# Set-up and first graph layer reworked: warm-up matmuls, bias columns through GpSimd, and normalisation, split and transposes of h interleaved with the adjacency loop

A Trainium2 kernel in raw Bass, reviewed for correctness before it was run.

## The reference

~~~python
import numpy as np
import jax
import jax.numpy as jnp
def _softmax(x, axis=-1):
    return jax.nn.softmax(x, axis=axis)
def _gelu(x):
    return jax.nn.gelu(x, approximate=True)
def _silu(x):
    return jax.nn.silu(x)
def _sigmoid(x):
    return jax.nn.sigmoid(x)
def _layernorm(x, axis=-1, eps=1e-05):
    m = jnp.mean(x, axis=axis, keepdims=True)
    v = jnp.var(x, axis=axis, keepdims=True)
    return (x - m) / jnp.sqrt(v + eps)
def _scatter_add(tgt, idx, src, axis=0):
    return tgt.at[idx].add(src)
def _segment_sum(src, seg, n):
    return jax.ops.segment_sum(src, seg, n)
kernel_name = 'mk_adj_preln_d2_adj_r2_8ea906'
def setup_inputs(seed: int=0):
    np.random.seed(seed)
    _w = jnp.asarray
    def _rec_inputs():
        import jax
        import jax.numpy as jnp
        _gk = jax.random.key(seed)
        x = -0.0002928 + 1 * jax.random.normal(jax.random.fold_in(_gk, 1), (2048, 256), jnp.float32)
        _w = (1.0 + jnp.arange(2048, dtype=jnp.float32)) ** (-0.5)
        _w = _w / _w.mean()
        _pij = jnp.clip(0.00195312 * _w[:, None] * _w[None, :], 0.0, 1.0)
        _a = jax.random.uniform(jax.random.fold_in(_gk, 2), (2048, 2048)) < _pij
        adj = _a.astype(jnp.int32)
        return (x, adj)
    x, adj = _rec_inputs()
    def _L0_gnn_setup():
        import jax, jax.numpy as jnp
        import numpy as np
        N, D_IN, D_OUT = (4096, 256, 256)
        key = jax.random.key(seed)
        ks = jax.random.split(key, 8)
        scale_in = 1.0 / np.sqrt(D_IN)
        scale_cat = 1.0 / np.sqrt(2 * D_OUT)
        return {'x': jax.random.normal(ks[0], (N, D_IN), dtype=jnp.float32), 'adj': jax.random.randint(ks[1], (N, N), 0, 2, dtype=jnp.int32), 'W_self': jax.random.uniform(ks[2], (D_IN, D_OUT), jnp.float32, -scale_in, scale_in), 'b_self': jax.random.uniform(ks[3], (D_OUT,), jnp.float32, -scale_in, scale_in), 'W_nb': jax.random.uniform(ks[4], (D_IN, D_OUT), jnp.float32, -scale_in, scale_in), 'b_nb': jax.random.uniform(ks[5], (D_OUT,), jnp.float32, -scale_in, scale_in), 'W_comb': jax.random.uniform(ks[6], (2 * D_OUT, D_OUT), jnp.float32, -scale_cat, scale_cat), 'b_comb': jax.random.uniform(ks[7], (D_OUT,), jnp.float32, -scale_cat, scale_cat)}
    _L0_gnn_all = _L0_gnn_setup()
    _L0_gnn_in = {k: v for k, v in _L0_gnn_all.items() if k in ('W_self', 'b_self', 'W_nb', 'b_nb', 'W_comb', 'b_comb')}
    del _L0_gnn_all
    def _L1_gnn_setup():
        import jax, jax.numpy as jnp
        import numpy as np
        N = 2048
        STATE_DIM = 256
        OUTPUT_DIM = 256
        N_STEPS = 5
        W_STD = 0.02
        def _lin_params(key, out_dim, in_dim):
            W = jax.random.normal(key, (out_dim, in_dim), dtype=jnp.float32) * W_STD
            b = jnp.zeros((out_dim,), dtype=jnp.float32)
            return (W, b)
        key = jax.random.key(seed)
        ks = jax.random.split(key, 10)
        prop_state = jax.random.normal(ks[0], (N, STATE_DIM), dtype=jnp.float32)
        A = jax.random.randint(ks[1], (N, N), 0, 2, dtype=jnp.int64)
        in_W, in_b = _lin_params(ks[2], STATE_DIM, STATE_DIM)
        out_W, out_b = _lin_params(ks[3], STATE_DIM, STATE_DIM)
        r_W, r_b = _lin_params(ks[4], STATE_DIM, 3 * STATE_DIM)
        z_W, z_b = _lin_params(ks[5], STATE_DIM, 3 * STATE_DIM)
        h_W, h_b = _lin_params(ks[6], STATE_DIM, 3 * STATE_DIM)
        o1_W, o1_b = _lin_params(ks[7], STATE_DIM, STATE_DIM)
        o2_W, o2_b = _lin_params(ks[8], OUTPUT_DIM, STATE_DIM)
        return {'prop_state': prop_state, 'A': A, 'in_W': in_W, 'in_b': in_b, 'out_W': out_W, 'out_b': out_b, 'r_W': r_W, 'r_b': r_b, 'z_W': z_W, 'z_b': z_b, 'h_W': h_W, 'h_b': h_b, 'o1_W': o1_W, 'o1_b': o1_b, 'o2_W': o2_W, 'o2_b': o2_b}
    _L1_gnn_all = _L1_gnn_setup()
    _L1_gnn_in = {k: v for k, v in _L1_gnn_all.items() if k in ('in_W', 'in_b', 'out_W', 'out_b', 'r_W', 'r_b', 'z_W', 'z_b', 'h_W', 'h_b', 'o1_W', 'o1_b', 'o2_W', 'o2_b')}
    del _L1_gnn_all
    return {'x': x, 'adj': adj, 'L0_gnn_W_self': _L0_gnn_in['W_self'], 'L0_gnn_b_self': _L0_gnn_in['b_self'], 'L0_gnn_W_nb': _L0_gnn_in['W_nb'], 'L0_gnn_b_nb': _L0_gnn_in['b_nb'], 'L0_gnn_W_comb': _L0_gnn_in['W_comb'], 'L0_gnn_b_comb': _L0_gnn_in['b_comb'], 'L1_gnn_in_W': _L1_gnn_in['in_W'], 'L1_gnn_in_b': _L1_gnn_in['in_b'], 'L1_gnn_out_W': _L1_gnn_in['out_W'], 'L1_gnn_out_b': _L1_gnn_in['out_b'], 'L1_gnn_r_W': _L1_gnn_in['r_W'], 'L1_gnn_r_b': _L1_gnn_in['r_b'], 'L1_gnn_z_W': _L1_gnn_in['z_W'], 'L1_gnn_z_b': _L1_gnn_in['z_b'], 'L1_gnn_h_W': _L1_gnn_in['h_W'], 'L1_gnn_h_b': _L1_gnn_in['h_b'], 'L1_gnn_o1_W': _L1_gnn_in['o1_W'], 'L1_gnn_o1_b': _L1_gnn_in['o1_b'], 'L1_gnn_o2_W': _L1_gnn_in['o2_W'], 'L1_gnn_o2_b': _L1_gnn_in['o2_b']}
def reference(x, adj, L0_gnn_W_self, L0_gnn_b_self, L0_gnn_W_nb, L0_gnn_b_nb, L0_gnn_W_comb, L0_gnn_b_comb, L1_gnn_in_W, L1_gnn_in_b, L1_gnn_out_W, L1_gnn_out_b, L1_gnn_r_W, L1_gnn_r_b, L1_gnn_z_W, L1_gnn_z_b, L1_gnn_h_W, L1_gnn_h_b, L1_gnn_o1_W, L1_gnn_o1_b, L1_gnn_o2_W, L1_gnn_o2_b):
    import jax
    import jax.numpy as jnp
    def _L0_gnn_ref(x, adj, W_self, b_self, W_nb, b_nb, W_comb, b_comb):
        import jax, jax.numpy as jnp
        import numpy as np
        N, D_IN, D_OUT = (4096, 256, 256)
        mask = (adj > 0).astype(x.dtype)
        deg = jnp.sum(mask, axis=1, keepdims=True)
        agg = mask @ x / jnp.maximum(deg, 1.0)
        self_f = x @ W_self + b_self
        nb_f = agg @ W_nb + b_nb
        combined = jnp.concatenate([self_f, nb_f], axis=-1)
        out = combined @ W_comb + b_comb
        return jax.nn.relu(out)
    def _L1_gnn_ref(prop_state, A, in_W, in_b, out_W, out_b, r_W, r_b, z_W, z_b, h_W, h_b, o1_W, o1_b, o2_W, o2_b):
        import jax, jax.numpy as jnp
        import numpy as np
        N = 2048
        STATE_DIM = 256
        OUTPUT_DIM = 256
        N_STEPS = 5
        W_STD = 0.02
        def _lin_params(key, out_dim, in_dim):
            W = jax.random.normal(key, (out_dim, in_dim), dtype=jnp.float32) * W_STD
            b = jnp.zeros((out_dim,), dtype=jnp.float32)
            return (W, b)
        Af = A.astype(prop_state.dtype)
        AfT = Af.T
        state = prop_state
        for _ in range(N_STEPS):
            s_in = state @ in_W.T + in_b
            s_out = state @ out_W.T + out_b
            a_in = Af @ s_in
            a_out = AfT @ s_out
            a = jnp.concatenate([a_in, a_out, state], axis=-1)
            r = jax.nn.sigmoid(a @ r_W.T + r_b)
            z = jax.nn.sigmoid(a @ z_W.T + z_b)
            joined = jnp.concatenate([a_in, a_out, r * state], axis=-1)
            h_hat = jnp.tanh(joined @ h_W.T + h_b)
            state = (1.0 - z) * state + z * h_hat
        out = jnp.tanh(state @ o1_W.T + o1_b) @ o2_W.T + o2_b
        return out
    h = jnp.maximum(_layernorm(x, axis=-1), 0.0)
    x = x + _L0_gnn_ref(h, adj, L0_gnn_W_self, L0_gnn_b_self, L0_gnn_W_nb, L0_gnn_b_nb, L0_gnn_W_comb, L0_gnn_b_comb)
    h = jnp.maximum(_layernorm(x, axis=-1), 0.0)
    x = x + _L1_gnn_ref(h, adj, L1_gnn_in_W, L1_gnn_in_b, L1_gnn_out_W, L1_gnn_out_b, L1_gnn_r_W, L1_gnn_r_b, L1_gnn_z_W, L1_gnn_z_b, L1_gnn_h_W, L1_gnn_h_b, L1_gnn_o1_W, L1_gnn_o1_b, L1_gnn_o2_W, L1_gnn_o2_b)
    return x
_drawn_inputs = setup_inputs
def setup_inputs(seed=0):
    import zlib
    import numpy as np
    out = dict(_drawn_inputs(seed))
    spreads = {'L1_gnn_in_b': (0.0, 0.479),
     'L1_gnn_out_b': (0.0, 0.464),
     'L1_gnn_r_b': (0.0, 0.8),
     'L1_gnn_z_b': (0.0, 0.8),
     'L1_gnn_h_b': (0.0, 0.781),
     'L1_gnn_o1_b': (0.0, 0.1),
     'L1_gnn_o2_b': (0.0, 0.1)}
    factors = {'L0_gnn_b_self': 6.031,
     'L0_gnn_b_nb': 5.329,
     'L0_gnn_b_comb': 3.171,
     'L1_gnn_in_W': 4.72,
     'L1_gnn_out_W': 4.379,
     'L1_gnn_r_W': 8.0,
     'L1_gnn_z_W': 8.0}
    for name, (base, spread) in spreads.items():
        noise = np.random.default_rng([zlib.crc32(name.encode()), seed]).standard_normal(out[name].shape)
        drawn = base * np.exp(spread * noise) if base else spread * noise
        out[name] = jnp.asarray(drawn.astype(out[name].dtype))
    for name, factor in factors.items():
        out[name] = (out[name] * factor).astype(out[name].dtype)
    return out
~~~

## The kernel before

This version passed the check below.

Parts that the change does not touch are left out, as marked.

~~~python
import concourse.bass as bass
from concourse import mybir
from contextlib import ExitStack
FP32 = mybir.dt.float32
FP16 = mybir.dt.float16
BF16 = mybir.dt.bfloat16
INT32 = mybir.dt.int32
ALU = mybir.AluOpType
ACT = mybir.ActivationFunctionType
P = 128
N = 2048
D = 256
NT = N // P
FT = D // P
NB = 4
BN = N // NB
BT = BN // P
GATES = 3 * D
KG = 6
STEPS = 5
HALF = NT // 2
M1, M2, M3, M4, M5, M6, M7 = range(7)
PLAIN = (M1, M6, M5, M2, M7, M3, M4)
EARLY = (M1, M2, M6, M5, M7, M3, M4)
LOADS = (M1, M6, M5, M2, M7, M3, M4)
SLOTS = 6
PARTS, AT_U2, AT_U3 = 9, 3, 9
ORDER = (0, 2, 1, 3)
LEAVES = ("L11", "L22", "L12", "L21")
SCALE = 2.0 ** 11
EPS = 1e-5
RING = 3
LEAD = 3
C_ID, C_ONE, C_END = 0, P, 2 * P
STAGE_AT = [8, 13, 14]
H2_BANKS = [6, 6, 6, 4]
H2_AT = 12
def graph_net(nc, x, adj, w_in, w_out, wg_t, w0_t, w_comb, w_o, cols, b_comb, o2_b, consts, out):
    ctx = ExitStack()
    with ctx:
        def sb(name, shape, dt):
            return ctx.enter_context(nc.sbuf_tensor(name, shape, dt))
        def sem(name):
            return ctx.enter_context(nc.semaphore(name))
        fused_d = nc.dram_tensor("fused_d", [P, 4, GATES], FP32, kind="Internal").ap()
        x1_d = nc.dram_tensor("x1_d", [P, NT, D], FP32, kind="Internal").ap()
        quad_d = nc.dram_tensor("quad_d", [2, 2, 7, P, HALF, BN], FP16, kind="Internal").ap()
        KB = 1024
# ... lines 49 to 53 left out
        A = at("A", 0, [P, NB, NT, BN], FP16)
        AT = at("AT", 64 * KB, [P, NB, NT, BN], FP16)
        SN = at("SN", 128 * KB, [P, NT, 2, D], FP16)
        work = at("work", 144 * KB, [P, 16384], mybir.dt.uint8)
        WG = at("WG", 160 * KB, [P, KG, GATES], FP32)
        ST = at("ST", 178 * KB, [P, FT, N], FP32)
        H = at("H", 194 * KB, [P, FT, BN], FP32)
        DR = at("DR", 198 * KB, [P, N], FP16)
# ... lines 62 to 65 left out
        LF = at("LF", 32 * KB, [P, 7, HALF, 2, P], FP16)
# ... lines 67 to 76 left out
        XS = at("XS", 152 * KB, [P, 4, BN], FP32)
        x1o = at("x1o", 64 * KB, [P, NT, D], FP32)
        res = at("res", 80 * KB, [P, NT, D], FP32)
        TT = at("TT", 0, [P, 2, 2, BN], FP32)
# ... lines 81 to 92 left out
        nrm = sb("nrm", [P, 4, NT], FP32)
        one16 = sb("one16", [P, P], FP16)
        hi_lo = work[:, :].bitcast(FP16).rearrange("p (t s d) -> p t s d", t=NT, s=2)
        f32w = work[:, :].bitcast(FP32)
        PQ = f32w[:, 0:2048].rearrange("p (k n) -> p k n", k=4)
        RS = f32w[:, 2048:3072].rearrange("p (k n) -> p k n", k=2)
        Z = f32w[:, 3072:4096].rearrange("p (k n) -> p k n", k=2)
        cand = PQ[:, 0:2, :]
        diag = work[:, 8192:16384].bitcast(FP16).rearrange("p (w t n) -> p w t n", w=2, t=NT)
        xs = SN[:, :, :, :].rearrange("p t s d -> p t (s d)").bitcast(FP32)
        wflat = WG[:, :, :].rearrange("p k n -> p (k n)")
        ring = wflat[:, 0:RING * 1024].bitcast(INT32).rearrange("p (s r w) -> p s r w", s=RING, r=2)
        W12 = wflat[:, 3072:4096].rearrange("p (k n) -> p k n", k=4)
        bias0 = wflat[:, 4096:4096 + D]
        u_tmp = wflat[:, 4096 + D:4096 + 2 * D]
        mask = DR[:, :].rearrange("p (r n) -> p r n", r=4)
        degA_all = DR[:, :]
        degT_all = H[:, :, :].rearrange("p k n -> p (k n)").bitcast(FP16)
        h2 = H[:, :, :].rearrange("p k n -> p (k n)").rearrange("p (q d) -> p q d", q=BT)
        Hf = H[:, :, :].rearrange("p k n -> p (k n)")
        one_col = cst[:, C_ONE:C_ONE + P]
        late = [A[:, c, 8:16, :].rearrange("p t n -> p (t n)").bitcast(FP32) for c in range(4)]
        wgR = [late[w][:, 0:2 * GATES].rearrange("p (k n) -> p k n", k=2) for w in range(2)]
        b_combR = late[0][:, 2 * GATES:2 * GATES + D]
        ioR = late[2][:, 0:4 * D].rearrange("p (w j f) -> p w j f", w=2, j=2)
        w0R = late[2][:, 4 * D:8 * D].rearrange("p (j n) -> p j n", j=2)
        wcR = late[3][:, 0:4 * D].rearrange("p (j n) -> p j n", j=4)
        L0 = late[3][:, 4 * D:4 * D + 4 * P].rearrange("p (k r) -> p k r", k=4)
        h32 = AT[:, 1, :, :].rearrange("p t n -> p (t n)").bitcast(FP32).rearrange("p (t d) -> p t d", t=NT)
        fusedS = AT[:, 3, :, :].rearrange("p t n -> p (t n)").bitcast(FP32)[:, 0:4 * GATES].rearrange(
            "p (k n) -> p k n", k=4)
        bank = [ctx.enter_context(nc.psum_tensor(f"bank{i}", [P, 512], FP32)) for i in range(8)]
        gate_bank = bank[4:8]
        ld_c, ld_w0, ld_o = sem("ld_c"), sem("ld_w0"), sem("ld_o")
        ld_w = [sem(f"ld_w_{w}") for w in ("in", "out")]
        ld_x = [sem(f"ld_x{i}") for i in range(2)]
        ld_ring = [sem(f"ld_ring{i}") for i in range(RING)]
        ld_wg = sem("ld_wg")
        st_fused, st_x1, st_out = sem("st_fused"), sem("st_x1"), sem("st_out")
        id16_ready = sem("id16_ready")
        left_ready = sem("left_ready")
        fused_ready = sem("fused_ready")
        fused_out = sem("fused_out")
        w12_out = sem("w12_out")
        setup_done = sem("setup_done")
        var_ready, sqrt_ready = sem("var_ready"), sem("sqrt_ready")
        h_ready = sem("h_ready")
        h_hi, h_lo = sem("h_hi"), sem("h_lo")
        hT_ready, hT_act, hT_dve = sem("hT_ready"), sem("hT_act"), sem("hT_dve")
        conv = sem("conv")
        tr_ready = sem("tr_ready")
        at_act, at_dve = sem("at_act"), sem("at_dve")
        mask_ready, mask_used = sem("mask_ready"), sem("mask_used")
        agg_act, agg_dve = sem("agg_act"), sem("agg_dve")
        rdeg_ready = sem("rdeg_ready")
# ... lines 148 to 185 left out
        def _(sp):
            x_v = x.rearrange("(t p) d -> p t d", p=P)
            for w, w_half in enumerate((w_in, w_out)):
                sp.dma_start(ioR[:, w], w_half.rearrange("(j p) f -> p j f", p=P)).then_inc(ld_w[w], 16)
                sp.dma_start(wgR[w],
                             wg_t[w * D:w * D + D, :].rearrange("(k p) n -> p k n", p=P)).then_inc(ld_w[w], 16)
            for h in range(2):
                sp.dma_start(xs[:, 8 * h:8 * h + 8, :], x_v[:, 8 * h:8 * h + 8, :]).then_inc(ld_x[h], 16)
            sp.dma_start(w0R, w0_t.rearrange("(j p) n -> p j n", p=P)).then_inc(ld_w0, 16)
            sp.dma_start(wcR, w_comb.rearrange("(j p) n -> p j n", p=P)).then_inc(ld_w0, 16)
            adj_v = adj.rearrange("(b h r p) (c w) -> b c h p r w", b=NB, h=2, r=2, p=P, c=4)
            for k in range(2 * 4 * NB):
# ... lines 198 to 245 left out
            sp.dma_start(x1o[:, :, :], x1_d).then_inc(ld_o, 16)
            sp.dma_start(ob[:, :], o2_b.partition_broadcast(P)).then_inc(ld_o, 16)
            out_v = out.rearrange("(t p) d -> p t d", p=P)
            for b in range(NB):
                sp.wait_ge(o2_dve, 2 * (b + 1))
                sp.dma_start(out_v[:, BT * b:BT * b + BT, :], res[:, BT * b:BT * b + BT, :]).then_inc(st_out, 16)
            sp.wait_ge(st_out, 16 * NB)
        @block.gpsimd
        def _(pool):
            pool.wait_ge(fused_out, 8)
            pool.dma_start(fused_d, fusedS).then_inc(st_fused, 16)
            for b in range(NB):
                pool.wait_ge(x1_ready, BT * (b + 1))
                pool.dma_start(x1_d[:, BT * b:BT * b + BT, :], xs[:, BT * b:BT * b + BT, :]).then_inc(st_x1, 16)
        @block.tensor
        def _(pe):
            ident = cst[:, C_ID:C_ID + P]
            def mm(o, l, r, start, stop, again=False):
                return pe.matmul(o, l, r, start=start, stop=stop, skip_group_check=again)
            for e in range(4):
                w, f = e // 2, e % 2
                if f == 0:
                    pe.wait_ge(ld_w[w], 32)
                if e >= 2:
                    pe.wait_ge(fused_out, 2 * (e - 1))
                for part, (lo, hi) in enumerate(((0, 512), (512, GATES))):
                    for j in range(2):
                        last = mm(bank[4 + 2 * (e % 2) + part][:, 0:hi - lo], ioR[:, w, j, f * P:f * P + P],
                                  wgR[w][:, j, lo:hi], j == 0, j == 1)
                    last.then_inc(fused_ready, 1)
            def turn_h(b):
                pe.wait_ge(h_ready, b + 1)
                if b < 2:
                    pe.wait_ge(fused_out, 2 * b + 6)
                else:
                    pe.wait_ge(hT_act, b - 1)
                    pe.wait_ge(hT_dve, b - 1)
                for f in range(FT):
                    for q in range(BT):
                        last = pe.transpose(bank[4 + 2 * (b % 2) + f][:, q * P:q * P + P],
                                            h32[:, BT * b + q, f * P:f * P + P], ident)
                last.then_inc(hT_ready, 1)
            pe.wait_ge(ld_c, 48)
            pe.wait_ge(ld_w0, 32)
            for w in range(2):
                for i in range(2):
                    for j in range(2):
                        last = mm(bank[w][:, i * D:i * D + D], w0R[:, j, w * D + i * P:w * D + i * P + P],
                                  wcR[:, 2 * w + j, :], j == 0, j == 1)
            pe.wait_ge(left_ready, 1)
            for j in range(4):
                mm(bank[2][:, 0:D], L0[:, j, :], wcR[:, j, :], j == 0, False)
            mm(bank[2][:, 0:D], cst[0:1, C_ONE:C_ONE + P], b_combR[0:1, :], False, True)
            turn_h(0)
            turn_h(1)
            for w in range(2):
                for t in range(6):
                    for j in range(2):
                        last = mm(bank[3][:, 6 * w + t:6 * w + t + 1], wgR[w][:, j, t * P:t * P + P],
                                  col[:, 2 * w + j:2 * w + j + 1], j == 0, j == 1)
            last.then_inc(setup_done, 1)
            turn_h(2)
            turn_h(3)
            def turn_adj(i):
                b, m = i // NT, i % NT
                pe.wait_ge(conv, 4 * (4 * b + m // 4 + 1))
                if i == 2:
                    pe.wait_ge(w12_out, 1)
                if i == 0:
                    pe.wait_ge(id16_ready, 1)
                    pe.wait_ge(hT_act, NB)
                    pe.wait_ge(hT_dve, NB)
                if i >= 3:
                    if i % 2 == 1:
                        pe.wait_ge(at_act, (i - 3) // 2 + 1)
                    else:
                        pe.wait_ge(at_dve, (i - 3) // 2 + 1)
                o = bank[3 + (i + 1) % 3][:, 0:256].bitcast(FP16)
                for q in range(BT):
                    last = pe.transpose(o[:, q * P:q * P + P], A[:, m // BT, BT * b + q, m % BT * P:m % BT * P + P], id16[:, :])
                last.then_inc(tr_ready, 1)
            def mean_sum(i):
                b, m = i // NT, i % NT
                pe.wait_ge(mask_ready, i + 1)
                if m == 0 and b == 0:
                    pe.wait_ge(h_hi, 4)
                    pe.wait_ge(h_lo, 4)
                    pe.wait_ge(w12_out, 1)
                if m == 0 and b > 0:
                    pe.wait_ge(agg_act, b)
                    pe.wait_ge(agg_dve, b)
                    pe.wait_ge(rdeg_ready, b)
                mk = mask[:, i % 4, :]
                for s in range(2):
                    for f in range(FT):
                        mm(bank[f][:, :], hi_lo[:, m, s, f * P:f * P + P], mk, m == 0 and s == 0,
                           m == NT - 1 and s == 1)
                for q in range(BT):
                    last = pe.matmul(bank[2][:, BT * b + q:BT * b + q + 1], mk[:, q * P:q * P + P],
                                     one16[:, 0:1], start=(i == 0 and q == 0), stop=(m == NT - 1),
                                     skip_group_check=True)
                last.then_inc(mask_used, 1)
            def dense(b, half):
                pe.wait_ge(agg_act, b + 1)
                pe.wait_ge(agg_dve, b + 1)
                if b > 0:
                    pe.wait_ge(s_act, b)
                    pe.wait_ge(s_dve, b)
                for q in (2 * half, 2 * half + 1):
                    if q >= 2:
                        pe.wait_ge(x1_ready, BT * b + q - 1)
                    n0 = b * BN + q * P
                    o = bank[6 + q % 2]
                    for f in range(FT):
                        mm(o[:, 0:D], ST[:, f, n0:n0 + P], W12[:, f, :], f == 0, f == 1)
# ... lines 361 to 365 left out
                pair = H2_BANKS[b]
                for f in range(FT):
                    for q in range(BT):
                        last = pe.transpose(bank[pair + f][:, q * P:q * P + P], h2[:, q, f * P:f * P + P], ident)
                last.then_inc(h2T_ready, 1)
            for i in range(LEAD):
                turn_adj(i)
            for i in range(NT * NB):
                mean_sum(i)
                if i % NT == H2_AT and i > NT:
                    turn_h2(i // NT - 1)
                if i + LEAD < NT * NB:
                    turn_adj(i + LEAD)
                if i % NT == NT - 1:
                    dense(i // NT, 0)
                if i % NT == 1 and i > NT:
                    dense(i // NT - 1, 1)
            def spread(b, m0, m1):
                def node_tile(m, first, end):
# ... lines 385 to 510 left out
            def gate_group(n, j, last_step):
# ... lines 512 to 524 left out
                def part(op, o):
                    for k in range(FT):
                        mm(o[:, :], W7[:, op, j, k, :], right[op][:, k, :], k == 0 and op in (M1, M5, M6), False, True)
                    mm(o[:, :], W7[:, op, j, 2, :], third[op], False, True, True).then_inc(part_ready, 1)
                if j == 0:
                    pe.wait_ge(x_ready, 4 * n + 1)
# ... lines 531 to 638 left out
        def _(act):
            def copy(o, i, scale=1.0, **kw):
                return nc.scalar.activation(o, i, ACT.Copy, scale=scale, **kw)
            act.dma_start(cst[:, :], consts).then_inc(ld_c, 16)
            act.dma_start(col[:, :], cols).then_inc(ld_c, 16)
            act.dma_start(b_combR[0:1, :], b_comb).then_inc(ld_c, 16)
            def convert(k, r):
                b, c, h = k // 8, k // 2 % 4, k % 2
                if r == 0:
                    act.wait_ge(ld_ring[k % RING], 16 * (k // RING + 1))
                if k == 16:
                    act.wait_ge(setup_done, 1)
                    act.wait_ge(st_fused, 16)
                t = BT * b + 2 * h + r
                copy(A[:, c, t, :], ring[:, k % RING, r, :],
                     accum_out=degA[:, t, c:c + 1]).then_inc(conv, 1)
            def move_adj(i):
                b, m = i // NT, i % NT
                act.wait_ge(tr_ready, i + 1)
                if i == NT:
                    act.wait_ge(hT_ready, NB)
                    act.wait_ge(h_lo, 4)
                if i == 3 * NT:
                    act.wait_ge(st_fused, 16)
                copy(AT[:, b, m, :], bank[3 + (i + 1) % 3][:, 0:256].bitcast(FP16),
                     accum_out=degT[:, m, b:b + 1]).then_inc(at_act, 1)
            for e in range(4):
                for part, (lo, hi) in enumerate(((0, 512), (512, GATES))):
                    act.wait_ge(fused_ready, 2 * e + part + 1)
                    copy(fusedS[:, e, lo:hi], bank[4 + 2 * (e % 2) + part][:, 0:hi - lo],
                         1.0 / SCALE).then_inc(fused_out, 1)
            act.wait_ge(var_ready, 1)
            nc.scalar.activation(nrm[:, 1, :], nrm[:, 0, :], ACT.Sqrt).then_inc(sqrt_ready, 1)
            for k in range(2):
                for r in range(2):
                    convert(k, r)
            for q in range(4):
                act.wait_ge(h_ready, q + 1)
                copy(hi_lo[:, BT * q:BT * q + BT, 0, :], h32[:, BT * q:BT * q + BT, :], SCALE).then_inc(h_hi, 1)
            def move_h(q):
                act.wait_ge(hT_ready, q + 1)
                copy(ST[:, 0, q * BN:q * BN + BN], bank[4 + 2 * (q % 2)][:, :]).then_inc(hT_act, 1)
            move_h(0)
            move_h(1)
            act.wait_ge(setup_done, 1)
            for w in range(2):
                copy(W12[:, 2 * w:2 * w + 2, :].rearrange("p k n -> p (k n)"), bank[w][:, :])
            copy(gcol[:, :, :].rearrange("p w t -> p (w t)"), bank[3][:, 0:12])
            copy(bias0, bank[2][:, 0:D]).then_inc(w12_out, 1)
            move_h(2)
            move_h(3)
            def block_end(b):
                def sums():
                    act.wait_ge(mask_used, NT * (b + 1))
                    if b > 0:
                        act.wait_ge(h2T_ready, b)
                        act.wait_ge(sn_lo, b)
                    copy(H[:, 0, :], bank[0][:, :], 1.0 / SCALE).then_inc(agg_act, 1)
                def root():
                    act.wait_ge(var_ready, b + 2)
                    nc.scalar.activation(nrm[:, 1, 0:BT], nrm[:, 0, 0:BT], ACT.Sqrt).then_inc(sqrt_ready, 1)
                def state():
                    act.wait_ge(h2_ready, b + 1)
                    act.wait_ge(st_x1, 16 * (b + 1))
                    copy(SN[:, BT * b:BT * b + BT, 0, :], h2, SCALE).then_inc(sn_hi, 1)
                def turned():
                    act.wait_ge(h2T_ready, b + 1)
                    copy(ST[:, 0, b * BN:b * BN + BN], bank[H2_BANKS[b]][:, :]).then_inc(s_act, 1)
                return sums, root, state, turned
            for i in range(NT * NB):
                k = 2 * (i // 4 + 1) + i % 4 // 2
                if k < 8 * NB:
                    convert(k, i % 2)
                if i % NT == 0 and i:
                    block_end(i // NT - 1)[0]()
                if i % 2 == 0:
                    move_adj(i)
                if i >= NT and i % NT in STAGE_AT:
                    block_end(i // NT - 1)[1 + STAGE_AT.index(i % NT)]()
            sums, root, state, turned = block_end(NB - 1)
            for stage in (sums, root, state, turned):
                stage()
            def out_pq(b):
                act.wait_ge(agg_done, b + 1)
                for f in range(FT):
                    copy(PQ[:, f, :], bank[f][:, :]).then_inc(pq_act, 1)
            def leaf_first(i, order, banks):
                p, k0 = i % 2, BT * (i % 2)
                for op in order:
# ... lines 728 to 730 left out
                    o = banks[op][:, :].rearrange("p (q n) -> p q n", q=BT)
                    copy(fresh[op][:, :, :], o).then_inc(leaf_act, 1)
                    copy(LF[:, (M1, M4, M2)[at_op], k0:k0 + BT, 0, :], o, SCALE).then_inc(leaf_hi, 1)
            def leaf_sums(i):
                k0 = BT * (i % 2)
                for count, op, m in ((2, "S2", M6), (1, "S1", M5), (3, "S3", M7), (4, "S4", M3)):
                    act.wait_ge(leaf_sum, 4 * i + count)
                    copy(LF[:, m, k0:k0 + BT, 0, :], fresh[op][:, :, :], SCALE).then_inc(leaf_hi, 1)
            def products(n, x):
                g = 5 * n + x
# ... lines 741 to 745 left out
                def take(what):
# ... lines 747 to 750 left out
                    if what == "c11" and n == 0 and x == 0:
                        act.wait_ge(sums_out[2], 16 * 4)
                    copy(o, i[:, :]).then_inc(prod_act, 1)
                if n % 2 == 0 and x == 0:
                    i = 2 * (n // 2) + 1
# ... lines 756 to 770 left out
            def gate_group(n, j, last_step):
# ... lines 772 to 776 left out
                act.wait_ge(part_ready, 7 * done + 1)
                copy(m1_buf[:, g % 2, :], a[:, :]).then_inc(part_act, 1)
                act.wait_ge(part_ready, 7 * done + 2)
                copy(buf[:, 2, :], c[:, :]).then_inc(part_act, 1)
                fresh_here = j == 0 and p == 1 and not last_step
                if fresh_here:
                    other = half_banks(g - 1)
                    leaf_first(n + 1, LEAVES[0:3], dict(zip(LEAVES, other)))
                for i, tile in enumerate(ORDER):
                    act.wait_ge(value_ready, 12 * n + 4 * j + i + 1)
                    f = tile // 2
                    nc.scalar.activation(buf[:, tile, :], buf[:, tile, :], ACT.Tanh if j == 2 else ACT.Sigmoid,
                                         bias=col[:, 10 + 2 * j + f:11 + 2 * j + f]).then_inc(squashed, 1)
                    if fresh_here and i == 1:
                        leaf_sums(n + 1)
                    if i == 2 and j == 2 and p == 1 and not last_step:
                        leaf_first(n + 2, ("L11",), {"L11": a})
            for b in range(NB):
# ... lines 795 to 797 left out
                for t in range(6):
                    act.wait_ge(gate_dve, 6 * b + t + 1)
                    v = (RS, Z, cand)[t // 2][:, t % 2, :]
                    nc.scalar.activation(v, v, ACT.Tanh if t >= 4 else ACT.Sigmoid,
                                         bias=col[:, 10 + t:11 + t]).then_inc(gate_act, 1)
                    if b == NB - 1 and t == 2:
                        act.wait_ge(quad_sum, 16)
# ... lines 805 to 813 left out
            for b in range(NB):
                for o in range(2):
# ... lines 816 to 818 left out
                    nc.scalar.activation(TT[:, b % 2, o, :], bank[2 * (b % 2) + o][:, :], ACT.Tanh,
                                         bias=col[:, 8 + o:9 + o]).then_inc(o1_act, 1)
        @block.vector
        def _(dve):
            v = nc.vector
            chain = [0]
            def link(ins):
                chain[0] += 1
                ins.then_inc(dve_chain, 1)
                dve.wait_ge(dve_chain, chain[0])
            def row_stats(tiles, base):
                for t in tiles:
                    if base == 0 and len(tiles) == NT and t % 8 == 0:
                        dve.wait_ge(ld_x[t // 8], 16)
                    ins = v.bn_stats(stat[:, t - base, :], xs[:, t, :])
                link(ins)
            def variance(tiles, base):
                for t in tiles:
                    ins = v.bn_aggr(mv[:, t - base, :], stat[:, t - base, :])
                link(ins)
                n = len(tiles)
                v.tensor_scalar(nrm[:, 0, 0:n], mv[:, 0:n, 1], EPS, None, ALU.add).then_inc(var_ready, 1)
            row_stats(range(NT), 0)
            variance(range(NT), 0)
            dve.wait_ge(ld_c, 48)
            link(v.tensor_copy(id16[:, :], cst[:, C_ID:C_ID + P]))
            v.tensor_copy(one16[:, :], cst[:, C_ONE:C_ONE + P]).then_inc(id16_ready, 1)
            for j in range(4):
                ins = v.tensor_scalar(L0[:, j, :], one_col, col[:, 4 + j:5 + j], None, ALU.mult)
            ins.then_inc(left_ready, 1)
            def newton(n, count):
                dve.wait_ge(sqrt_ready, count)
                ve, rt, sc, rs = (nrm[:, j, 0:n] for j in range(4))
                link(v.reciprocal(sc, rt))
                link(v.tensor_tensor(sc, sc, ve, ALU.mult))
                link(v.tensor_tensor(sc, sc, rt, ALU.add))
                link(v.tensor_scalar(sc, sc, 0.5, None, ALU.mult))
                link(v.reciprocal(rs, sc))
            newton(NT, 1)
            for q in range(4):
                for t in range(BT * q, BT * q + BT):
                    ins = v.tensor_scalar(h32[:, t, :], xs[:, t, :], mv[:, t, 0:1], nrm[:, 3, t:t + 1],
                                          ALU.subtract, ALU.mult)
                link(ins)
                hq = h32[:, BT * q:BT * q + BT, :].rearrange("p t d -> p (t d)")
                v.tensor_scalar(hq, hq, 0.0, None, ALU.max).then_inc(h_ready, 1)
            for q in range(4):
                dve.wait_ge(h_hi, q + 1)
                v.scalar_tensor_tensor(out=hi_lo[:, BT * q:BT * q + BT, 1, :], in0=h32[:, BT * q:BT * q + BT, :],
                                       scalar=SCALE, in1=hi_lo[:, BT * q:BT * q + BT, 0, :],
                                       op0=ALU.mult, op1=ALU.subtract).then_inc(h_lo, 1)
                dve.wait_ge(hT_ready, q + 1)
                v.tensor_copy(ST[:, 1, q * BN:q * BN + BN], bank[5 + 2 * (q % 2)][:, :]).then_inc(hT_dve, 1)
            def move_adj(i):
                b, m = i // NT, i % NT
                dve.wait_ge(tr_ready, i + 1)
                if i == 3 * NT + 1:
                    dve.wait_ge(st_fused, 16)
                v.tensor_scalar(AT[:, b, m, :], bank[3 + (i + 1) % 3][:, 0:256].bitcast(FP16), 1.0, None, ALU.mult,
                                ALU.add, accum_out=degT[:, m, b:b + 1]).then_inc(at_dve, 1)
            def make_mask(i):
                b, m = i // NT, i % NT
# ... lines 881 to 884 left out
                if i >= 4:
                    dve.wait_ge(mask_used, i - 3)
                v.tensor_scalar(mask[:, i % 4, :], AT[:, b, m, :], 0.0, None, ALU.is_gt).then_inc(mask_ready, 1)
            def sums(b):
                dve.wait_ge(mask_used, NT * (b + 1))
                if b > 0:
                    dve.wait_ge(h2T_ready, b)
                    dve.wait_ge(sn_hi, b)
                v.tensor_scalar(H[:, 1, :], bank[1][:, :], 1.0 / SCALE, None, ALU.mult).then_inc(agg_dve, 1)
                tiles = slice(BT * b, BT * b + BT)
                v.tensor_scalar(rdeg[:, tiles], bank[2][:, tiles], 1.0, None, ALU.max).then_inc(rdeg_ready, 1)
                dve.wait_ge(rdeg_ready, b + 1)
                link(v.reciprocal(rdeg[:, tiles], rdeg[:, tiles]))
            def residual(b, half):
                for q in (2 * half, 2 * half + 1):
# ... lines 900 to 906 left out
                    v.scalar_tensor_tensor(out=xs[:, t, :], in0=u, scalar=0.0, in1=xs[:, t, :],
                                           op0=ALU.max, op1=ALU.add).then_inc(x1_ready, 1)
                    dve.wait_ge(x1_ready, t + 1)
            def normed(b):
# ... lines 911 to 914 left out
                link(ins)
                v.tensor_scalar(Hf, Hf, 0.0, None, ALU.max).then_inc(h2_ready, 1)
            def state(b):
                dve.wait_ge(sn_hi, b + 1)
                tiles = slice(BT * b, BT * b + BT)
                v.scalar_tensor_tensor(out=SN[:, tiles, 1, :], in0=h2, scalar=SCALE, in1=SN[:, tiles, 0, :],
                                       op0=ALU.mult, op1=ALU.subtract).then_inc(sn_lo, 1)
            def turned(b):
                dve.wait_ge(h2T_ready, b + 1)
                v.tensor_copy(ST[:, 1, b * BN:b * BN + BN], bank[H2_BANKS[b] + 1][:, :]).then_inc(s_dve, 1)
            for i in range(NT * NB + 1):
                if i:
                    make_mask(i - 1)
                if i % NT == 0 and i:
                    sums(i // NT - 1)
                if i % 2 == 1:
                    move_adj(i)
                if i > NT and i % NT in (2, 4):
                    residual(i // NT - 1, i % NT // 4)
                b = i // NT - 1
                if i > NT and i % NT in (5, 6):
# ... lines 936 to 954 left out
            for w in range(2):
                for t in range(NT):
                    ins = v.tensor_scalar(diag[:, w, t, :], id16[:, :], degs[:, w, t:t + 1], None, ALU.mult)
            ins.then_inc(diag_ready, 1)
            newton(BT, NB + 1)
            normed(NB - 1)
# ... lines 961 to 974 left out
            def leaf_sums(i, l21):
# ... lines 976 to 978 left out
                dve.wait_ge(leaf_lo, 7 * i + 3)
                v.tensor_tensor(l22, l21, l22, ALU.add).then_inc(leaf_sum, 1)
                dve.wait_ge(leaf_sum, 4 * i + 1)
                v.tensor_tensor(s2, l22, l11, ALU.subtract).then_inc(leaf_sum, 1)
                dve.wait_ge(leaf_sum, 4 * i + 2)
                v.tensor_tensor(l11, l11, l21, ALU.subtract).then_inc(leaf_sum, 1)
                v.tensor_tensor(l12, l12, s2, ALU.subtract).then_inc(leaf_sum, 1)
            SPLITS = (("L11", M1), ("L22", M4), ("L12", M2), ("S2", M6), ("S1", M5), ("S3", M7), ("S4", M3))
            def leaf_low(i, first, end):
                k0 = BT * (i % 2)
                for e in range(first, end):
# ... lines 990 to 995 left out
                    v.scalar_tensor_tensor(out=LF[:, m, k0:k0 + BT, 1, :], in0=fresh[op][:, :, :], scalar=SCALE,
                                           in1=LF[:, m, k0:k0 + BT, 0, :], op0=ALU.mult,
                                           op1=ALU.subtract).then_inc(leaf_lo, 1)
            def quad_sums(p):
                for x, m in ((0, AT), (1, A)):
# ... lines 1001 to 1006 left out
                    done = 8 * p + 4 * x
                    v.tensor_tensor(t1, b12, b11, ALU.subtract).then_inc(quad_sum, 1)
                    dve.wait_ge(quad_sum, done + 1)
                    v.tensor_tensor(t2, b22, t1, ALU.subtract).then_inc(quad_sum, 1)
                    dve.wait_ge(quad_sum, done + 2)
                    v.tensor_tensor(t3, t2, b11, ALU.subtract).then_inc(quad_sum, 1)
                    v.tensor_tensor(t4, b21, t2, ALU.subtract).then_inc(quad_sum, 1)
            def first_step(b):
                nodes = slice(b * BN, b * BN + BN)
                c = chain[0] + 10 * b
                def add_bias(t):
                    o = (RS, Z, cand)[t // 2][:, t % 2, :]
                    dve.wait_ge(gate_ready, 6 * b + t + 1)
                    v.scalar_tensor_tensor(out=o, in0=degA_all[:, nodes], scalar=gcol[:, 0, t:t + 1],
                                           in1=gate_bank[t % 4][:, :], op0=ALU.mult,
                                           op1=ALU.add).then_inc(dve_chain, 1)
                    dve.wait_ge(dve_chain, c + t + 1)
                    v.scalar_tensor_tensor(out=o, in0=degT_all[:, nodes], scalar=gcol[:, 1, t:t + 1],
                                           in1=o, op0=ALU.mult, op1=ALU.add).then_inc(gate_dve, 1)
                out_pq(b)
                add_bias(0)
                add_bias(1)
                for f in range(FT):
                    dve.wait_ge(gate_act, 6 * b + f + 1)
                    v.tensor_tensor(RS[:, f, :], RS[:, f, :], ST[:, f, nodes], ALU.mult).then_inc(rs_ready, 1)
                add_bias(2)
                add_bias(3)
# ... lines 1034 to 1039 left out
                for f in range(FT):
                    new = cand[:, f, :]
                    dve.wait_ge(gate_act, 6 * b + 5 + f)
                    v.tensor_tensor(new, new, ST[:, f, nodes], ALU.subtract).then_inc(dve_chain, 1)
                    dve.wait_ge(dve_chain, c + 6 + 2 * f + 1)
                    v.tensor_tensor(new, new, Z[:, f, :], ALU.mult).then_inc(dve_chain, 1)
                    dve.wait_ge(dve_chain, c + 6 + 2 * f + 2)
                    v.tensor_tensor(ST[:, f, nodes], ST[:, f, nodes], new, ALU.add).then_inc(state_ready, 1)
            def products(n, x):
                g = 5 * n + x
# ... lines 1050 to 1059 left out
                taken("m1")
                v.tensor_tensor(u2, b[:, :], m1, ALU.add).then_inc(prod_dve, 1)
                dve.wait_ge(prod_ready, base + place(n, x, M7) + 1)
                v.tensor_tensor(u3, b[:, :], m1, ALU.add).then_inc(prod_dve, 1)
                dve.wait_ge(prod_ready, base + place(n, x, M3) + 1)
                dve.wait_ge(prod_dve, 5 * done + 1)
                v.tensor_tensor(x2[:, 0, :], c[:, :], u2, ALU.add).then_inc(prod_dve, 1)
                dve.wait_ge(prod_dve, 5 * done + 2)
                taken("m5")
                v.tensor_tensor(x2[:, 1, :], u3, m5, ALU.add).then_inc(prod_dve, 1)
                if x == 1:
                    dve.wait_ge(prod_dve, 5 * done + 4)
                    dve.wait_ge(x_ready, 4 * n + 1)
                    v.tensor_tensor(XT2[:, :, :], X22[:, :, :], X12[:, :, :], ALU.subtract).then_inc(x_ready, 1)
                dve.wait_ge(prod_ready, base + place(n, x, M4) + 1)
                v.tensor_tensor(x1[:, 1, :], b[:, :], m1, ALU.add).then_inc(prod_dve, 1)
                taken("c11")
                dve.wait_ge(prod_dve, 5 * done + 5)
# ... lines 1078 to 1236 left out
def kernel(**inputs):
# ... lines 1238 to 1262 left out
    args = [nc.dram_tensor(f"in_{k}", v.shape, mybir.dt.from_np(v.dtype), kind="ExternalInput").ap()
            for k, v in arrays.items()]
    out = nc.dram_tensor("out", (N, D), FP32, kind="ExternalOutput").ap()
# ... lines 1266 to 1269 left out
~~~

## The change

The change shortens the serial prologue before the adjacency loop. TensorE is kept busy on zeros while the first weights load, the Sqrt table is touched early, and the gate bias columns are formed by GpSimd products plus a matmul against ones. The normalised rows are kept pre-scaled by `SCALE` and without the relu, which is applied when the fp16 high and low halves are made and when the transposes leave PSUM. The last two quarters of normalisation, the splits after the first, the bias matmuls and the four transposes of h now run inside the first sixteen trips of the adjacency loop.

~~~diff
--- before.py
+++ after.py
@@ -34,8 +34,12 @@
 C_ID, C_ONE, C_END = 0, P, 2 * P
 STAGE_AT = [8, 13, 14]
 H2_BANKS = [6, 6, 6, 4]
 H2_AT = 12
+HIGH_AT = [2, 5, 8]
+TURN_AT = [5, 7, 9, 11]
+BIAS_AT = 1
+WARM = 10
 def graph_net(nc, x, adj, w_in, w_out, wg_t, w0_t, w_comb, w_o, cols, b_comb, o2_b, consts, out):
     ctx = ExitStack()
     with ctx:
         def sb(name, shape, dt):
@@ -98,8 +102,9 @@
         RS = f32w[:, 2048:3072].rearrange("p (k n) -> p k n", k=2)
         Z = f32w[:, 3072:4096].rearrange("p (k n) -> p k n", k=2)
         cand = PQ[:, 0:2, :]
         diag = work[:, 8192:16384].bitcast(FP16).rearrange("p (w t n) -> p w t n", w=2, t=NT)
+        idle16 = work[:, 0:2 * BN].bitcast(FP16)
         xs = SN[:, :, :, :].rearrange("p t s d -> p t (s d)").bitcast(FP32)
         wflat = WG[:, :, :].rearrange("p k n -> p (k n)")
         ring = wflat[:, 0:RING * 1024].bitcast(INT32).rearrange("p (s r w) -> p s r w", s=RING, r=2)
         W12 = wflat[:, 3072:4096].rearrange("p (k n) -> p k n", k=4)
@@ -118,8 +123,10 @@
         w0R = late[2][:, 4 * D:8 * D].rearrange("p (j n) -> p j n", j=2)
         wcR = late[3][:, 0:4 * D].rearrange("p (j n) -> p j n", j=4)
         L0 = late[3][:, 4 * D:4 * D + 4 * P].rearrange("p (k r) -> p k r", k=4)
         h32 = AT[:, 1, :, :].rearrange("p t n -> p (t n)").bitcast(FP32).rearrange("p (t d) -> p t d", t=NT)
+        scaled = AT[:, 2, :, :].rearrange("p t n -> p (t n)").bitcast(FP32)[:, 0:4 * GATES].rearrange(
+            "p (w j n) -> p w j n", w=2, j=2)
         fusedS = AT[:, 3, :, :].rearrange("p t n -> p (t n)").bitcast(FP32)[:, 0:4 * GATES].rearrange(
             "p (k n) -> p k n", k=4)
         bank = [ctx.enter_context(nc.psum_tensor(f"bank{i}", [P, 512], FP32)) for i in range(8)]
         gate_bank = bank[4:8]
@@ -134,8 +141,10 @@
         fused_ready = sem("fused_ready")
         fused_out = sem("fused_out")
         w12_out = sem("w12_out")
         setup_done = sem("setup_done")
+        w12_sum, gsum, gcol_out = sem("w12_sum"), sem("gsum"), sem("gcol_out")
+        warm = sem("warm")
         var_ready, sqrt_ready = sem("var_ready"), sem("sqrt_ready")
         h_ready = sem("h_ready")
         h_hi, h_lo = sem("h_hi"), sem("h_lo")
         hT_ready, hT_act, hT_dve = sem("hT_ready"), sem("hT_act"), sem("hT_dve")
@@ -251,18 +260,35 @@
                 sp.dma_start(out_v[:, BT * b:BT * b + BT, :], res[:, BT * b:BT * b + BT, :]).then_inc(st_out, 16)
             sp.wait_ge(st_out, 16 * NB)
         @block.gpsimd
         def _(pool):
+            pool.wait_ge(ld_c, 48)
+            for w in range(2):
+                pool.wait_ge(ld_w[w], 32)
+                for j in range(2):
+                    nc.gpsimd.tensor_scalar(scaled[:, w, j, :], wgR[w][:, j, :], col[:, 2 * w + j:2 * w + j + 1], None,
+                                            ALU.mult).then_inc(gsum, 1)
+                pool.wait_ge(gsum, 3 * w + 2)
+                nc.gpsimd.tensor_tensor(scaled[:, w, 0, :], scaled[:, w, 0, :], scaled[:, w, 1, :],
+                                        ALU.add).then_inc(gsum, 1)
             pool.wait_ge(fused_out, 8)
             pool.dma_start(fused_d, fusedS).then_inc(st_fused, 16)
+            pool.wait_ge(h_hi, 1)
+            for q in range(1, 4):
+                pool.wait_ge(h_ready, q + 1)
+                nc.gpsimd.tensor_scalar(hi_lo[:, BT * q:BT * q + BT, 0, :], h32[:, BT * q:BT * q + BT, :], 0.0, None,
+                                        ALU.max).then_inc(h_hi, 1)
             for b in range(NB):
                 pool.wait_ge(x1_ready, BT * (b + 1))
                 pool.dma_start(x1_d[:, BT * b:BT * b + BT, :], xs[:, BT * b:BT * b + BT, :]).then_inc(st_x1, 16)
         @block.tensor
         def _(pe):
             ident = cst[:, C_ID:C_ID + P]
             def mm(o, l, r, start, stop, again=False):
                 return pe.matmul(o, l, r, start=start, stop=stop, skip_group_check=again)
+            pe.wait_ge(warm, 2)
+            for e in range(WARM):
+                mm(bank[7][:, :], idle16[:, 0:P], idle16[:, :], True, True)
             for e in range(4):
                 w, f = e // 2, e % 2
                 if f == 0:
                     pe.wait_ge(ld_w[w], 32)
@@ -274,16 +300,16 @@
                                   wgR[w][:, j, lo:hi], j == 0, j == 1)
                     last.then_inc(fused_ready, 1)
             def turn_h(b):
                 pe.wait_ge(h_ready, b + 1)
-                if b < 2:
-                    pe.wait_ge(fused_out, 2 * b + 6)
+                if b == 0:
+                    pe.wait_ge(gcol_out, 1)
                 else:
-                    pe.wait_ge(hT_act, b - 1)
-                    pe.wait_ge(hT_dve, b - 1)
+                    pe.wait_ge(hT_act, b)
+                    pe.wait_ge(hT_dve, b)
                 for f in range(FT):
                     for q in range(BT):
-                        last = pe.transpose(bank[4 + 2 * (b % 2) + f][:, q * P:q * P + P],
+                        last = pe.transpose(bank[6 + f][:, q * P:q * P + P],
                                             h32[:, BT * b + q, f * P:f * P + P], ident)
                 last.then_inc(hT_ready, 1)
             pe.wait_ge(ld_c, 48)
             pe.wait_ge(ld_w0, 32)
@@ -291,31 +317,27 @@
                 for i in range(2):
                     for j in range(2):
                         last = mm(bank[w][:, i * D:i * D + D], w0R[:, j, w * D + i * P:w * D + i * P + P],
                                   wcR[:, 2 * w + j, :], j == 0, j == 1)
-            pe.wait_ge(left_ready, 1)
-            for j in range(4):
-                mm(bank[2][:, 0:D], L0[:, j, :], wcR[:, j, :], j == 0, False)
-            mm(bank[2][:, 0:D], cst[0:1, C_ONE:C_ONE + P], b_combR[0:1, :], False, True)
-            turn_h(0)
-            turn_h(1)
-            for w in range(2):
-                for t in range(6):
-                    for j in range(2):
-                        last = mm(bank[3][:, 6 * w + t:6 * w + t + 1], wgR[w][:, j, t * P:t * P + P],
-                                  col[:, 2 * w + j:2 * w + j + 1], j == 0, j == 1)
-            last.then_inc(setup_done, 1)
-            turn_h(2)
-            turn_h(3)
+            last.then_inc(w12_sum, 1)
+            def biases():
+                pe.wait_ge(left_ready, 1)
+                pe.wait_ge(fused_out, 8)
+                for j in range(4):
+                    mm(bank[7][:, 0:D], L0[:, j, :], wcR[:, j, :], j == 0, False)
+                mm(bank[7][:, 0:D], cst[0:1, C_ONE:C_ONE + P], b_combR[0:1, :], False, True)
+                pe.wait_ge(gsum, 6)
+                for w in range(2):
+                    for t in range(6):
+                        last = mm(bank[6][:, 6 * w + t:6 * w + t + 1], scaled[:, w, 0, t * P:t * P + P],
+                                  cst[:, C_ONE:C_ONE + 1], True, True)
+                last.then_inc(setup_done, 1)
             def turn_adj(i):
                 b, m = i // NT, i % NT
                 pe.wait_ge(conv, 4 * (4 * b + m // 4 + 1))
-                if i == 2:
-                    pe.wait_ge(w12_out, 1)
                 if i == 0:
                     pe.wait_ge(id16_ready, 1)
-                    pe.wait_ge(hT_act, NB)
-                    pe.wait_ge(hT_dve, NB)
+                    pe.wait_ge(fused_out, 8)
                 if i >= 3:
                     if i % 2 == 1:
                         pe.wait_ge(at_act, (i - 3) // 2 + 1)
                     else:
@@ -326,11 +348,12 @@
                 last.then_inc(tr_ready, 1)
             def mean_sum(i):
                 b, m = i // NT, i % NT
                 pe.wait_ge(mask_ready, i + 1)
+                if m % BT == 0 and b == 0:
+                    pe.wait_ge(h_hi, m // BT + 1)
+                    pe.wait_ge(h_lo, m // BT + 1)
                 if m == 0 and b == 0:
-                    pe.wait_ge(h_hi, 4)
-                    pe.wait_ge(h_lo, 4)
                     pe.wait_ge(w12_out, 1)
                 if m == 0 and b > 0:
                     pe.wait_ge(agg_act, b)
                     pe.wait_ge(agg_dve, b)
@@ -347,8 +370,11 @@
                 last.then_inc(mask_used, 1)
             def dense(b, half):
                 pe.wait_ge(agg_act, b + 1)
                 pe.wait_ge(agg_dve, b + 1)
+                if b == 0:
+                    pe.wait_ge(hT_act, NB)
+                    pe.wait_ge(hT_dve, NB)
                 if b > 0:
                     pe.wait_ge(s_act, b)
                     pe.wait_ge(s_dve, b)
                 for q in (2 * half, 2 * half + 1):
@@ -371,8 +397,12 @@
             for i in range(LEAD):
                 turn_adj(i)
             for i in range(NT * NB):
                 mean_sum(i)
+                if i == BIAS_AT:
+                    biases()
+                if i in TURN_AT:
+                    turn_h(TURN_AT.index(i))
                 if i % NT == H2_AT and i > NT:
                     turn_h2(i // NT - 1)
                 if i + LEAD < NT * NB:
                     turn_adj(i + LEAD)
@@ -661,8 +691,10 @@
                 if i == 3 * NT:
                     act.wait_ge(st_fused, 16)
                 copy(AT[:, b, m, :], bank[3 + (i + 1) % 3][:, 0:256].bitcast(FP16),
                      accum_out=degT[:, m, b:b + 1]).then_inc(at_act, 1)
+            act.wait_ge(warm, 2)
+            nc.scalar.activation(nrm[:, 2, 0:1], nrm[:, 3, 0:1], ACT.Sqrt)
             for e in range(4):
                 for part, (lo, hi) in enumerate(((0, 512), (512, GATES))):
                     act.wait_ge(fused_ready, 2 * e + part + 1)
                     copy(fusedS[:, e, lo:hi], bank[4 + 2 * (e % 2) + part][:, 0:hi - lo],
@@ -671,23 +703,22 @@
             nc.scalar.activation(nrm[:, 1, :], nrm[:, 0, :], ACT.Sqrt).then_inc(sqrt_ready, 1)
             for k in range(2):
                 for r in range(2):
                     convert(k, r)
-            for q in range(4):
-                act.wait_ge(h_ready, q + 1)
-                copy(hi_lo[:, BT * q:BT * q + BT, 0, :], h32[:, BT * q:BT * q + BT, :], SCALE).then_inc(h_hi, 1)
             def move_h(q):
                 act.wait_ge(hT_ready, q + 1)
-                copy(ST[:, 0, q * BN:q * BN + BN], bank[4 + 2 * (q % 2)][:, :]).then_inc(hT_act, 1)
-            move_h(0)
-            move_h(1)
-            act.wait_ge(setup_done, 1)
+                nc.scalar.activation(ST[:, 0, q * BN:q * BN + BN], bank[6][:, :], ACT.Relu,
+                                     scale=1.0 / SCALE).then_inc(hT_act, 1)
+            def combined():
+                act.wait_ge(setup_done, 1)
+                copy(gcol[:, :, :].rearrange("p w t -> p (w t)"), bank[6][:, 0:12])
+                copy(bias0, bank[7][:, 0:D]).then_inc(gcol_out, 1)
+            act.wait_ge(h_ready, 1)
+            nc.scalar.activation(hi_lo[:, 0:BT, 0, :], h32[:, 0:BT, :], ACT.Relu).then_inc(h_hi, 1)
+            act.wait_ge(w12_sum, 1)
             for w in range(2):
-                copy(W12[:, 2 * w:2 * w + 2, :].rearrange("p k n -> p (k n)"), bank[w][:, :])
-            copy(gcol[:, :, :].rearrange("p w t -> p (w t)"), bank[3][:, 0:12])
-            copy(bias0, bank[2][:, 0:D]).then_inc(w12_out, 1)
-            move_h(2)
-            move_h(3)
+                ins = copy(W12[:, 2 * w:2 * w + 2, :].rearrange("p k n -> p (k n)"), bank[w][:, :])
+            ins.then_inc(w12_out, 1)
             def block_end(b):
                 def sums():
                     act.wait_ge(mask_used, NT * (b + 1))
                     if b > 0:
@@ -706,14 +737,20 @@
                     copy(ST[:, 0, b * BN:b * BN + BN], bank[H2_BANKS[b]][:, :]).then_inc(s_act, 1)
                 return sums, root, state, turned
             for i in range(NT * NB):
                 k = 2 * (i // 4 + 1) + i % 4 // 2
+                if i == 0:
+                    move_adj(0)
                 if k < 8 * NB:
                     convert(k, i % 2)
                 if i % NT == 0 and i:
                     block_end(i // NT - 1)[0]()
-                if i % 2 == 0:
+                if i % 2 == 0 and i:
                     move_adj(i)
+                if i - 4 == BIAS_AT:
+                    combined()
+                if i - 4 in TURN_AT:
+                    move_h(TURN_AT.index(i - 4))
                 if i >= NT and i % NT in STAGE_AT:
                     block_end(i // NT - 1)[1 + STAGE_AT.index(i % NT)]()
             sums, root, state, turned = block_end(NB - 1)
             for stage in (sums, root, state, turned):
@@ -837,8 +874,10 @@
                     ins = v.bn_aggr(mv[:, t - base, :], stat[:, t - base, :])
                 link(ins)
                 n = len(tiles)
                 v.tensor_scalar(nrm[:, 0, 0:n], mv[:, 0:n, 1], EPS, None, ALU.add).then_inc(var_ready, 1)
+            v.memset(idle16, 0.0).then_inc(warm, 1)
+            v.memset(nrm[:, 3, 0:1], 1.0).then_inc(warm, 1)
             row_stats(range(NT), 0)
             variance(range(NT), 0)
             dve.wait_ge(ld_c, 48)
             link(v.tensor_copy(id16[:, :], cst[:, C_ID:C_ID + P]))
@@ -853,23 +892,29 @@
                 link(v.tensor_tensor(sc, sc, ve, ALU.mult))
                 link(v.tensor_tensor(sc, sc, rt, ALU.add))
                 link(v.tensor_scalar(sc, sc, 0.5, None, ALU.mult))
                 link(v.reciprocal(rs, sc))
-            newton(NT, 1)
-            for q in range(4):
+                return rs
+            rs = newton(NT, 1)
+            link(v.tensor_scalar(rs, rs, SCALE, None, ALU.mult))
+            def normal(q):
                 for t in range(BT * q, BT * q + BT):
                     ins = v.tensor_scalar(h32[:, t, :], xs[:, t, :], mv[:, t, 0:1], nrm[:, 3, t:t + 1],
                                           ALU.subtract, ALU.mult)
-                link(ins)
-                hq = h32[:, BT * q:BT * q + BT, :].rearrange("p t d -> p (t d)")
-                v.tensor_scalar(hq, hq, 0.0, None, ALU.max).then_inc(h_ready, 1)
-            for q in range(4):
+                ins.then_inc(h_ready, 1)
+            def low(q):
+                dve.wait_ge(h_ready, q + 1)
                 dve.wait_ge(h_hi, q + 1)
                 v.scalar_tensor_tensor(out=hi_lo[:, BT * q:BT * q + BT, 1, :], in0=h32[:, BT * q:BT * q + BT, :],
-                                       scalar=SCALE, in1=hi_lo[:, BT * q:BT * q + BT, 0, :],
-                                       op0=ALU.mult, op1=ALU.subtract).then_inc(h_lo, 1)
+                                       scalar=0.0, in1=hi_lo[:, BT * q:BT * q + BT, 0, :],
+                                       op0=ALU.max, op1=ALU.subtract).then_inc(h_lo, 1)
+            def turned_h(q):
                 dve.wait_ge(hT_ready, q + 1)
-                v.tensor_copy(ST[:, 1, q * BN:q * BN + BN], bank[5 + 2 * (q % 2)][:, :]).then_inc(hT_dve, 1)
+                v.tensor_scalar(ST[:, 1, q * BN:q * BN + BN], bank[7][:, :], 0.0, 1.0 / SCALE,
+                                ALU.max, ALU.mult).then_inc(hT_dve, 1)
+            normal(0)
+            normal(1)
+            low(0)
             def move_adj(i):
                 b, m = i // NT, i % NT
                 dve.wait_ge(tr_ready, i + 1)
                 if i == 3 * NT + 1:
@@ -922,8 +967,14 @@
             def turned(b):
                 dve.wait_ge(h2T_ready, b + 1)
                 v.tensor_copy(ST[:, 1, b * BN:b * BN + BN], bank[H2_BANKS[b] + 1][:, :]).then_inc(s_dve, 1)
             for i in range(NT * NB + 1):
+                if i in HIGH_AT:
+                    low(HIGH_AT.index(i) + 1)
+                if i in HIGH_AT[:2]:
+                    normal(HIGH_AT.index(i) + 2)
+                if i - 4 in TURN_AT:
+                    turned_h(TURN_AT.index(i - 4))
                 if i:
                     make_mask(i - 1)
                 if i % NT == 0 and i:
                     sums(i // NT - 1)
~~~

## The check

The check is the build for the chip, then a run in the instruction-level simulator with its race detector on. The run must end, and the outputs must be finite and agree with the reference within bounds. The ways it can end:

A. it passes
B. a data race: two accesses to the same memory (SBUF, PSUM or DRAM) that nothing orders, a PSUM bank conflict among them
C. a semaphore race: a wait that different increments can meet, or an increment or clear that is not ordered with a wait and can change what the wait sees
D. deadlock or hang: instructions wait on each other for ever, whether the build finds the cycle, the simulator stops, or the run times out
E. NaN or inf turns up in an output or on the way
F. wrong values: finite, but they differ from the reference by more than the check allows
G. a read of memory that was never written or still holds another tile's data, or an access out of bounds
H. the build refuses the kernel: no space, an operand or instruction that the hardware rules do not allow, or a check of the builder such as low-precision accumulation
I. the chip stops the program with an error

## The review, before the run

The riskiest points are the interleaving of five in-order engines, the shared banks 6 and 7, and the overlays in `work` and `AT`.

**Deadlock, trip by trip.**
- `biases()` at PE trip 1 needs `left_ready`, `fused_out` 8 and `gsum` 6. None depends on the loop. GpSimd counts 2, 3, 5, 6 against its waits 2 and 5.
- `turn_h(0)` at PE trip 5 waits `gcol_out`, raised by ACT at trip 5. ACT's last move before that is `move_adj(4)`, needing `tr_ready` 5, which PE gives at trip 1 after `biases()`.
- `turn_h(1)` at trip 7 needs `hT_act` 1 and `hT_dve` 1, from trip 9 of ACT and DVE. ACT first does `move_adj(8)`, whose transpose PE issues at trip 5. DVE's `make_mask(7)` needs `mask_used` 4.
- `turn_h(2)` at 9 and `turn_h(3)` at 11 have the same slack: ACT's preceding moves are 10 and 12, turned at PE trips 7 and 9.
- `turn_adj(12)` needs `conv` 16, reached by ACT's trip-11 convert (4 + 12), before `move_h(1)`.
- `low(1..3)` at DVE trips 2, 5 and 8 need GpSimd's highs, which need `h_ready` 2, 3 and 4. Those come from `normal(1)` before the loop, `normal(2)` at trip 2 and `normal(3)` at trip 5. PE wants the lows at `mean_sum` 4, 8 and 12, so no cycle forms.

**Semaphores.** `h_hi` has two producers. GpSimd runs `pool.wait_ge(h_hi, 1)` before its own increments, so value 1 can only come from ACT and 2 to 4 only from GpSimd in order. `warm` gets two DVE increments and both waiters ask for 2. `hT_act` and `hT_dve` reach 4, as `dense(0, ...)` requires.

**PSUM.**
- Banks 6 and 7 pass from the fused products (`fused_out` 8) to `biases`, then to `combined` (`gcol_out`), the four `turn_h` (`hT_act`, `hT_dve`) and `dense(0)` (both waits for `NB`). Each hand-over has a wait.
- Banks 0 and 1 are freed by `w12_out` before `mean_sum(0)`.
- Bank 3 now starts with `turn_adj(2)`, so dropping that wait is sound. Banks 4 and 5 are covered by `fused_out` 8.
- Bank 2 starts fresh; its first degree matmul has `start=True`, clearing written bits over the bank, as the Trainium skill's PSUM page describes.
- The twelve bias columns each start and stop; a later start clears bits, not the data of earlier columns.

**SBUF overlays.**
- `idle16` shares bytes with `hi_lo[:, 0]`. ACT writes there only after `fused_ready`, which PE raises after the warm matmuls; DVE's low half follows through `h_hi`.
- `scaled` is in `AT[:, 2]`, first overwritten at trip 32. ACT has passed `setup_done` by then, and DVE has waited on later PE increments.
- `h32` is in `AT[:, 1]`, overwritten from trip 16. ACT waits `hT_ready` 4 and `h_lo` 4, and the latter implies all GpSimd reads. DVE took `hT_ready` 4 at trip 15.
- GpSimd's reads of `wgR` finish before `gsum` 6, hence before `setup_done`, which `convert(16)` awaits.
- `bias0` and `gcol` now complete with `gcol_out`; PE waits on it before any increment that leads DVE to them.
- The dummy Sqrt touches `nrm[:, 2:4, 0:1]`. DVE overwrites those only after `sqrt_ready`, later on ACT, and the input was set by memset.

**Numerics.** `rs * SCALE` is exact. A normalised value over 256 features is below 16, so the scaled one is below 32768, inside fp16. High and low halves sum to the same scaled relu as before; `sums` still divides by `SCALE`. Both copies into `ST` apply relu and `1/SCALE`. Later `newton` calls remain unscaled.

**Build rules.** GpSimd touches only SBUF. The views of `scaled` and `idle16` have the right sizes (3072 fp32, 512 fp16). Four more semaphores are few against the 256 on the core, of which some are reserved.

Least trusted: the two-engine `h_hi` protocol and the bank 6/7 hand-over from `combined` to `turn_h(0)`, together with readers in parts left out. Both close on visible lines.

A 0.86, B 0.05, C 0.02, D 0.03, E 0.005, F 0.015, G 0.01, H 0.01, I 0.00
Forecast: A

## The result

The version passed the check. It also gave the right result on a Trainium2 chip.

## Which parts matter

Each of these was run through the same check:

- the change without its part at lines 675 to 716 (from `for q in range(4):`) of the kernel before: produced NaN or inf ("NonfiniteError: work_52 has 129360 nonfinite elements, 98.69384765625%")

## Why

**The scale of `h32` and its readers.** `link(v.tensor_scalar(rs, rs, SCALE, None, ALU.mult))` puts 2^11 into the row factor, so `h32` holds the scaled value without the relu. Every reader follows.
- The high half of quarter 0 is an ACT `Relu` with no scale. Quarters 1 to 3 are a GpSimd `max` with 0.0.
- The low half is `max` then `subtract`.
- `move_h` and `turned_h` apply the relu and `1.0 / SCALE` as the transposes leave PSUM.

A normalised value over 256 features stays below 16, so the scaled one stays below 32768, inside fp16.

The run with a part left out decides this point. It keeps the old ACT code, `copy(hi_lo[...], h32[...], SCALE)`, on an `h32` that is already scaled. The factor becomes 2^22, and any value of magnitude above about 65504 / 2^22 = 0.0156 overflows fp16.

The message fits: 129360 elements at 98.69384765625% gives a total of 131072, which is 128 × `BT` × `D`, one quarter of the high half. A roughly normal distribution has about 1.2% of its values inside ±0.0156, against 1.3% finite.

**The interleaved loop.** Take q = 1.
- In PE's order at trip 7, `turn_h(1)` comes before `turn_adj(10)`. It waits for `hT_act` 1.
- In ACT's order, `move_adj(8)` at trip 8 comes before `move_h(0)` at trip 9. PE issued `turn_adj(8)` at trip 5, so ACT is free to arrive.

With an offset of 6 in place of the 4 in `i - 4 in TURN_AT`, `move_h(0)` would sit at ACT trip 11, after `move_adj(10)`. ACT would then wait for `turn_adj(10)`, which PE issues only after `turn_h(1)`, and PE would wait for ACT: a cycle (not run). The DVE side holds because `turned_h(0)` at trip 9 needs nothing PE issues after `turn_h(1)`. The waits at the head of `make_mask` are left out above.

**Banks 6 and 7.** After the warm-up matmuls in bank 7, four users follow one another: the fused products, the bias results, the four transposes of h and `dense(0, ...)`.
- The fused products end at `pe.wait_ge(fused_out, 8)`, which PE meets in `turn_adj(0)` before the loop and again inside `biases()`.
- The bias results end at `pe.wait_ge(gcol_out, 1)` in `turn_h(0)`.
- Each later transpose waits for `hT_act` and `hT_dve` at `b`.
- `dense(0, ...)` waits for both at `NB`.

The pair of banks no longer alternates. Keeping the old `b - 1` would have let `turn_h(1)` write over quarter 0 before ACT and DVE had finished reading it (not run).

**`h_hi` with two producers.** GpSimd runs `pool.wait_ge(h_hi, 1)` before its first increment of `h_hi`. Value 1 can therefore come only from ACT, and 2 to 4 only from GpSimd. Without that line, a GpSimd quarter could satisfy a wait meant for quarter 0 (not run).

**Memory used twice.** `idle16` lies over `hi_lo[:, 0]`. ACT reaches its first high half only after `fused_ready`, which PE raises after the warm matmuls. `h32` fills `AT[:, 1]`; ACT's `move_adj(16)` waits for `hT_ready` at `NB` and `h_lo` at 4.

**Not settled.** The left-out run shows a failure of values only. The orderings rest on the clean pass and on reading, and no run removed a wait on its own. That run would also have had ACT waiting before the loop for `h_ready` 3, which DVE now raises inside it. Whether it would have hung was not reached.

## On a chip

The version gave the right result on a Trainium2 chip, so this kernel's values are confirmed there. The check counts a PSUM bank conflict as a data race, and it reported none. By the Trainium skill's PSUM page the hardware does not arbitrate two engines meeting in one bank and quadrant but reports an error; on banks 6 and 7 the hand-over waits in the code are what prevent it.

## The review in hindsight

The forecast of A was right. On ordering, the deciding step was the trip-by-trip count under "Deadlock": "ACT first does `move_adj(8)`, whose transpose PE issues at trip 5". It compares the position of both engines in code order rather than trusting that the offset of four is enough.

On values, the deciding step was following the moved factor to each reader: "High and low halves sum to the same scaled relu as before; `sums` still divides by `SCALE`. Both copies into `ST` apply relu and `1/SCALE`." The left-out run confirms that this is a place where a partial edit breaks. With the old ACT copy, the scale is applied twice and fp16 overflows. The bound "below 32768, inside fp16" is the number that separates the two versions.

The places named as least trusted, `h_hi` and the bank 6 and 7 hand-over, were closed by lines that hold; the readers in the parts left out rest on the pass.

## What to carry to other kernels

When a scale factor or a relu moves between a producer and its consumers, list every reader of that buffer on every engine and check that each dropped or added exactly its share. With fp16 outputs, work out the largest value both with the factor applied once and with it applied twice. When work moves into a shared loop, compare for each cross-engine wait what the producing engine must pass first with what the waiting engine has already issued.
